# A change to a kernel

A Trainium2 kernel in raw Bass for eight cores. Each change is traced through the code before it is run; then its result is given, and at the end why.

## The inputs

From the reference program:

~~~python
kernel_name = 'mk_seq_postln_d1_jaxref_2048_860b9f'
def setup_inputs(seed: int = 0):
    np.random.seed(seed)
    _w = jnp.asarray
    def _L0_attn_setup():
        import jax, jax.numpy as jnp
        import numpy as np
        D_INNER = 2048
        D_STATE = 16
        DT_RANK = 128
        BATCH = 2
        SEQLEN = 2048
        key = jax.random.key(seed)
        ks = jax.random.split(key, 5)
        x = jax.random.normal(ks[0], (BATCH, SEQLEN, D_INNER), dtype=jnp.float32)
        x_proj_w = jax.random.normal(ks[1], (DT_RANK + 2 * D_STATE, D_INNER), dtype=jnp.float32) * (1.0 / np.sqrt(D_INNER))
        dt_proj_w = jax.random.normal(ks[2], (D_INNER, DT_RANK), dtype=jnp.float32) * (1.0 / np.sqrt(DT_RANK))
        dt_proj_b = jax.random.normal(ks[3], (D_INNER,), dtype=jnp.float32) * 0.1
        a_init = jnp.broadcast_to(jnp.arange(1, D_STATE + 1, dtype=jnp.float32)[None, :], (D_INNER, D_STATE))
        A_log = jnp.log(a_init)
        D_param = jnp.ones((D_INNER,), dtype=jnp.float32)
        return {'x': x, 'x_proj_w': x_proj_w, 'dt_proj_w': dt_proj_w, 'dt_proj_b': dt_proj_b, 'A_log': A_log, 'D_param': D_param}
    _L0_attn_in = _L0_attn_setup()
    def _L0_ffn_setup():
        import jax, jax.numpy as jnp
        import numpy as np
        EPS = 1e-07
        CURVATURE = 1.0
        MAX_NORM_RATIO = 0.99
        B, L, N, K = (4, 2048, 2048, 2048)
        def _ternary_init(key, n, k):
            rand = jax.random.normal(key, (n, k), dtype=jnp.float32)
            threshold = 0.5 * jnp.mean(jnp.abs(rand))
            return jnp.where(rand > threshold, 1.0, jnp.where(rand < -threshold, -1.0, 0.0)).astype(jnp.float32)
        key = jax.random.key(seed)
        kx, kw = jax.random.split(key)
        x = jax.random.normal(kx, (B, L, N), dtype=jnp.float32)
        weight = _ternary_init(kw, N, K)
        scale = jnp.full((K,), 1.0 / np.sqrt(N), dtype=jnp.float32)
        return {'x': x, 'weight': weight, 'scale': scale}
    _L0_ffn_in = _L0_ffn_setup()
    _d = {
        "L0_attn_x": _L0_attn_in["x"],
        "L0_attn_x_proj_w": _L0_attn_in["x_proj_w"],
        "L0_attn_dt_proj_w": _L0_attn_in["dt_proj_w"],
        "L0_attn_dt_proj_b": _L0_attn_in["dt_proj_b"],
        "L0_attn_A_log": _L0_attn_in["A_log"],
        "L0_attn_D_param": _L0_attn_in["D_param"],
        "L0_ffn_weight": _L0_ffn_in["weight"],
        "L0_ffn_scale": _L0_ffn_in["scale"],
    }
    _x0 = _d["L0_attn_x"]
    _d["L0_attn_x"] = jax.random.normal(jax.random.fold_in(jax.random.key(seed), 1), (8, 2048, 2048), dtype=_x0.dtype)
    del _x0
    return _d
~~~

## The kernel

This version passes the check below. Parts that the changes do not touch are left out, as marked.

~~~python
import numpy as np
import ml_dtypes
import concourse.bass as bass
import concourse.mybir as mybir
from concourse.bass_utils import run_bass_kernel_spmd
from contextlib import ExitStack
F32 = mybir.dt.float32
BF16 = mybir.dt.bfloat16
AF = mybir.ActivationFunctionType
ALU = mybir.AluOpType
L = 2048
DM = 2048
NST = 16
TL = 512
NCH = L // TL
NDT = DM // 128
NKT = 16
NTB = TL // 128
NP = NST // 2
STEPS = NDT * NP
NK = NCH * STEPS
NJ = NCH * NDT
# ... lines 23 to 25 left out
RD = 1.0 / DM
SEMS = (
    "const_in", "xpw_in", "dtw_in", "wc0", "wc1", "xq0", "xq1", "xq2",
    "xq3", "bct_in",
    "bc_scr", "ut0", "ut1", "ut2", "rt_in", "et0", "et1", "w0", "w1",
    "out_st", "memsets",
    "crep0", "crep2", "crep4", "crep6", "crep7", "ht0", "ht1", "ht2",
    "yt_mm", "bc_mm", "du_mm", "dpre_mm", "b_mm", "y_mm", "d_mm", "mean_mm",
# ... lines 34 to 46 stand in the diff
LAST = NCH - 1
S_MEAN = 10
S_MROW = 18
S_FFN = 13
S_RT = 13
S_SRR = (48, 52, 56, 60)
# ... lines 53 to 60 stand in the diff
S_BC = 90
S_DU = 106
S_XQ = (20, 30, 44, 74)
# ... lines 64 to 69 left out
P_STEP = 3
NR = 26
NG = 5
# ... lines 73 to 85 stand in the diff
    if tb is None:
        return base + ROWS.index(name) + 1
    return base + len(ROWS) + tb * len(PER_TB) + PER_TB.index(name) + 1
def n_last(name):
    return ROWS_LAST.index(name) + 1
# ... lines 91 to 94 left out
def r2_at(k, after):
    for c in range(LAST):
        for tb in range(NTB):
            if (c + 1) * STEPS + S_R2[tb] + after == k:
                return c, tb
    return None
# ... lines 101 to 104 left out
    return next(st for st in range(STEPS) if ffn_at(st) >= 17 * (kt + 1))
def partial_tiles():
    tiles = []
    for kt in range(NKT):
        st = P_FFN + sum(tiles) // P_STEP
        tiles.append(min((st - 16) // NP + 1, NDT - 2))
    return tiles
PART = partial_tiles()
def part_at(st):
# ... lines 114 to 123 stand in the diff
    return ("u_h", j + 1) if j < 2 else ("u", j - 1)
def gth(k):
    j, p = divmod(k, NP)
    return j * len(GP) + GP.index(p) + 1
class K:
    def build(s):
# ... lines 130 to 142 left out
        s.out_d = dr("out", [L, DM], F32, kind="ExternalOutput").ap()
        s.wbf_d = dr("wbf", [NKT, 128, NDT, 128], BF16, kind="Internal").ap()
        s.bcscr_d = dr("bcscr", [NP, 2 * TL], BF16, kind="Internal").ap()
        with ExitStack() as ctx:
            def sb(name, shape, dt):
                return ctx.enter_context(nc.sbuf_tensor(name, shape, dt))
# ... lines 149 to 156 left out
            s.eye_b = sb("eye_b", [128, 128], BF16)
            s.avg_b = sb("avg_b", [128, 128], BF16)
            s.sel_b = sb("sel_b", [128, 1], BF16)
            s.cw_scl = sb("cw_scl", [128, 1], F32)
            s.state = sb("state", [128, NDT, NST], BF16)
# ... lines 162 to 169 stand in the diff
            s.x_b = sb("x_b", [128, 24, TL], BF16)
            s.du_b = sb("du_b", [128, TL], BF16)
            s.bc32 = sb("bc32", [32, TL], BF16)
            s.bcT = sb("bcT", [128, NTB, 32], BF16)
            s.delta = sb("delta", [128, 3, TL], BF16)
            s.u_b = sb("u_b", [128, 2, TL], BF16)
            s.uT = sb("uT", [128, 3, NTB, 128], BF16)
            s.diagB = sb("diagB", [128, NP, NTB, 2, 128], BF16)
# ... lines 178 to 183 left out
            s.r_b = sb("r_b", [128, NR, TL], BF16)
            s.rT = sb("rT", [128, NTB, DM], BF16)
            s.w_sl = sb("w_sl", [128, 2, NDT, 128], BF16)
            s.e_k = sb("e_k", [128, 2, TL], BF16)
            s.eT = sb("eT", [128, NTB, DM], BF16)
            s.r2_b = sb("r2_b", [128, DM], F32)
            late_a = s.diagB[:].rearrange("p k b n t -> p (k b n t)"
                                          ).bitcast(F32)
# ... lines 192 to 198 stand in the diff
            s.ps_y = pb[:, 0:512]
# ... lines 200 to 206 stand in the diff
            s.sem = {nm: ctx.enter_context(nc.semaphore(nm)) for nm in SEMS}
            block = ctx.enter_context(nc.Block())
            block.sync(s.sync_program)
# ... lines 210 to 216 left out
    def part(s, kt):
        if kt == 15:
            return s.u_b[:].rearrange("p s t -> p (s t)").bitcast(F32)
        if kt in (9, 10):
            f = s.c_xpw[:].rearrange("p d r -> p (d r)").bitcast(F32)
            return f[:, (kt - 9) * TL:(kt - 8) * TL]
        if kt in (12, 13):
            f = s.c_dtw[:].bitcast(F32)
            return f[:, (kt - 12) * TL:(kt - 11) * TL]
        q = s.part_x(kt)
        return s.x_b[:, q:q + 2, :].rearrange("p s t -> p (s t)").bitcast(F32)
# ... lines 228 to 238 stand in the diff
        return s.C_rep[:, kt % NG, kt // NG % 2, :]
    def t(s, name):
        names = ("mean", "srr", "see", "r2sum", "r2sq", "lnq", "rq", "nmr",
                 "nm", "mm", "bq", "m2", "var", "ve", "epse", "lnve", "rs2",
                 "v2r", "v2", "lv", "v", "w", "num", "a", "d", "ld", "rd",
                 "f1", "o", "om", "lo", "ro", "f2", "ff", "srd", "w1",
                 "nm0", "sb", "ffe", "ffs", "mean2", "two", "arg", "c1")
        return s.tok[:, names.index(name), :]
    def sync_program(s, e):
        S = s.sem
# ... lines 249 to 257 left out
        for k in range(NK):
# ... lines 259 to 278 left out
            if c + 1 < NCH and st - (STEPS - 1) in GP:
                s.sync_crep(e, c + 1, st - (STEPS - 1))
            if 1 <= c < NCH and st + 1 in GP:
                s.sync_crep(e, c, st + 1)
            for g in range(NKT):
                if k == S_SUM - 4 + SUM_GAP * g:
# ... lines 285 to 316 stand in the diff
                e.wait_ge(S["e_ev"], n + 1)
                if kt == 0 and c > 0:
                    e.wait_ge(S["sq"], c * NTB)
                e.dma_start_transpose(
                    out=s.eT[:, :, kt * 128:(kt + 1) * 128],
                    in_=s.e_k[:, n % 2, :]
                ).then_inc(S["et1" if n % 2 else "et0"], 16)
    def sync_et_last(s, e, kt):
        S = s.sem
# ... lines 326 to 342 stand in the diff
        S = s.sem
        k = j * NP + TP[w]
# ... lines 345 to 352 left out
        S = s.sem
# ... lines 354 to 365 left out
    def sync_crep(s, e, c, p):
        S = s.sem
        if p == 0:
            e.wait_ge(S["bc_scr"], (c + 1) * 16)
        if c > 0:
            e.wait_ge(S["cmul"], gth(c * STEPS - NP + p))
# ... lines 372 to 375 left out
    def sync_ut(s, e, j):
        S = s.sem
        e.wait_ge(S[tile_u(j)[0]], tile_u(j)[1])
        if j >= 3:
            e.wait_ge(S["b_mm"], (j - 2) * NP)
# ... lines 381 to 387 stand in the diff
            e.wait_ge(S["r2"], c * NTB)
        e.dma_start_transpose(
            out=s.rT[:, :, i * 128:(i + 1) * 128],
            in_=s.r_b[:, (c * NDT + i) % NR, :]).then_inc(S["rt_in"], 16)
    def load_w(s, e, g):
        S = s.sem
# ... lines 394 to 398 left out
        if g >= NCH * NKT + 2:
            e.wait_ge(S["part_mm"], g - NCH * NKT - 1)
        elif g >= 2:
            e.wait_ge(S["ffn_mm"], g - 1)
        e.dma_start(out=s.w_sl[:, g % 2, 0:n, :],
                    in_=s.wbf_d[g % NKT, :, 0:n, :]
# ... lines 405 to 421 stand in the diff
        for q in range(4):
            s.gpsimd_x(e, 0, q)
# ... lines 424 to 428 left out
        for k in range(NK):
# ... lines 430 to 455 left out
            hit = r2_at(k, 5)
            if hit and hit[0] == LAST - 1:
                s.gpsimd_norm(e, hit[1])
# ... lines 459 to 466 stand in the diff
            e.wait_ge(S["d_mm"], (c * 4 + q - 6) * 4 + 4)
        j = c * NDT + q * 4
        xin = s.xT_d.rearrange("(dt p) l -> p dt l", p=128)[
            :, q * 4:q * 4 + 4, c * TL:(c + 1) * TL]
        e.dma_start(out=s.x_b[:, j % 24:j % 24 + 4, :], in_=xin
                    ).then_inc(S["xq%d" % q], 16)
    def tile_u(s, e, j, done):
        S = s.sem
# ... lines 475 to 480 left out
        e.tensor_tensor(s.u_b[:, j % 2, :], s.delta[:, j % 3, :],
                        s.x_slot(j), ALU.mult).then_inc(done, 1)
    def gpsimd_carry(s, e, j):
        S = s.sem
        e.wait_ge(S["a0"], j - NDT + 1)
        e.wait_ge(S["st_ev"], (j - NDT) * 2 + 2)
        if j - NDT >= 3:
            e.wait_ge(S["b_mm"], (j - 2) * NP)
# ... lines 489 to 493 left out
        S = s.sem
# ... lines 495 to 505 left out
    def diag_b(s, e, c, p, done):
        S = s.sem
        e.wait_ge(S["bct_in"], (c + 1) * 16)
        if c > 0:
            e.wait_ge(S["b_mm"], c * STEPS - NP + p + 1)
# ... lines 511 to 517 left out
        S = s.sem
# ... lines 519 to 527 left out
    def token_values(s, e, c, st):
        S = s.sem
        row = S["row"]
        t = s.t
        tt, ts = e.tensor_tensor, e.tensor_scalar
# ... lines 533 to 545 left out
        if st == S_V2:
            e.wait_ge(S["see"], (c + 1) * NTB)
            e.wait_ge(S["arow"], n_arow(c, "rs2"))
            tt(t("v2r"), t("see"), t("rs2"), ALU.mult).then_inc(row, 1)
# ... lines 550 to 552 left out
        if st == S_V2 + 2:
            e.wait_ge(S["arow"], n_arow(c, "w"))
            ts(t("num"), t("w"), -1.0, 1.0, ALU.mult, ALU.add
               ).then_inc(row, 1)
            ts(t("a"), t("v"), EPS_F, None, ALU.add).then_inc(row, 1)
            ts(t("w1"), t("w"), 1.0, None, ALU.add).then_inc(row, 1)
            after("w1")
            tt(t("d"), t("w1"), t("a"), ALU.mult).then_inc(row, 1)
        if st == S_V2 + 4:
            e.wait_ge(S["arow"], n_arow(c, "rd"))
            tt(t("f1"), t("num"), t("rd"), ALU.mult).then_inc(row, 1)
            after("f1")
            tt(t("o"), t("f1"), t("v"), ALU.mult).then_inc(row, 1)
            after("o")
            ts(t("om"), t("o"), EPS_F, None, ALU.max).then_inc(row, 1)
        if st == S_V2 + 6:
            e.wait_ge(S["arow"], n_arow(c, "ro"))
# ... lines 570 to 572 left out
            tt(t("ff"), t("f1"), t("f2"), ALU.mult).then_inc(row, 1)
    def token_mean(s, e, c, tb):
        row = s.sem["row"]
        t = s.t
        tt = e.tensor_tensor
        col = slice(tb, tb + 1)
# ... lines 579 to 581 left out
        e.wait_ge(row, n_row(c, "mm", tb))
        tt(t("bq")[:, col], t("epse")[:, col], t("mm")[:, col],
           ALU.subtract).then_inc(row, 1)
    def gpsimd_r2(s, e, c, tb):
        S = s.sem
        t = s.t
        row = S["row"]
# ... lines 589 to 595 stand in the diff
        e.tensor_scalar(t("nm0")[:, col], t("r2sum")[:, col], -RD, None,
                        ALU.mult).then_inc(row, 1)
        e.wait_ge(row, n_row(c, "nm0", tb))
        e.tensor_tensor(t("nm")[:, col], t("nm0")[:, col],
                        t("mean")[:, col], ALU.subtract).then_inc(row, 1)
        s.token_mean(e, c, tb)
    def gpsimd_norm(s, e, tb):
        S = s.sem
        t = s.t
        col = slice(tb, tb + 1)
        e.wait_ge(S["nmr"], n_a2(LAST - 1, tb))
# ... lines 607 to 627 stand in the diff
        for dt in range(NDT):
            if dt % 4 == 0:
# ... lines 630 to 633 left out
        e.wait_ge(S["du_ev"], 1)
        s.dpre_mm(e, 0, s.ps_f(1))
# ... lines 636 to 642 stand in the diff
            j, p = divmod(k, NP)
            if p == 0 and 2 <= j + 2 < NJ:
                s.tensor_dpre(e, j + 2)
            if 0 <= k + 1 < NK:
# ... lines 647 to 672 left out
    def tensor_dpre(s, e, j):
        S = s.sem
# ... lines 675 to 678 left out
        if dt == 3 and c > 0:
            e.wait_ge(S["mrow_ev"], c)
# ... lines 681 to 686 left out
        S = s.sem
# ... lines 688 to 701 left out
    def tensor_yt(s, e, k):
        S = s.sem
# ... lines 704 to 710 left out
        for tb in range(NTB):
            for n in range(2):
                mm = e.matmul(s.ps_y[:, tb * 128:(tb + 1) * 128],
# ... lines 714 to 717 left out
    def tensor_b(s, e, k):
        S = s.sem
# ... lines 720 to 730 left out
        for tb in range(NTB):
            for n in range(2):
                mm = e.matmul(
# ... lines 734 to 736 left out
            if tb == 0 and c > 0:
                if p == 0:
                    e.wait_ge(S["carry"], j - NDT + 1)
                e.matmul(s.ps_b[:, k % 2, 1, 0:1], s.eye_b[:],
                         s.carry[:, j % 3, p:p + 1], start=False, stop=True,
                         skip_group_check=True)
        mm.then_inc(S["b_mm"], 1)
    def tensor_misc(s, e, k, c, st):
        S = s.sem
# ... lines 746 to 770 left out
    def tensor_ffn(s, e, k, c, st):
        S = s.sem
        if c == 0 and st >= S_SUM and (st - S_SUM) % SUM_GAP == 0:
            g = (st - S_SUM) // SUM_GAP
            if g < NKT:
# ... lines 776 to 778 left out
                for dt in range(NDT):
                    mm = e.matmul(s.ps_f(g)[:, 0:128], s.avg_b[:],
# ... lines 781 to 806 left out
    def mrow_mm(s, e):
        for tb in range(NTB):
            e.matmul(s.ps_m[:, tb:tb + 1],
                     s.mean_b[:, tb * 128:(tb + 1) * 128],
                     s.sel_b[:, 0:1], start=True, stop=True,
                     skip_group_check=True).then_inc(s.sem["mrow_mm"], 1)
    def tensor_part(s, e, st):
        S = s.sem
        for m in range(part_at(st), part_at(st + 1)):
# ... lines 816 to 818 left out
            if i == 0:
                if kt < 2:
                    e.wait_ge(S["e_ev"], LAST * NKT - 1 + kt)
                else:
                    e.wait_ge(S["part_ev"], kt - 1)
                e.wait_ge(S["w1" if g % 2 else "w0"], (g // 2 + 1) * 16)
            if i == PART[kt] - 1:
                e.wait_ge(S["r_ev"], LAST * NDT + i + 1)
            mm = e.matmul(s.ps_f(kt), s.w_sl[:, g % 2, i, :],
                          s.r_b[:, (LAST * NDT + i) % NR, :],
                          start=(i == 0), stop=(i == PART[kt] - 1))
            if i == PART[kt] - 1:
                mm.then_inc(S["part_mm"], 1)
    def tensor_mean_last(s, e, dt):
        S = s.sem
        if dt == 0:
            e.wait_ge(S["sp_exp"], NJ)
        e.wait_ge(S["r_ev"], LAST * NDT + dt + 1)
# ... lines 837 to 839 left out
    def tensor_rest(s, e):
        S = s.sem
# ... lines 842 to 845 left out
        e.wait_ge(S["mean_ev"], NCH)
        s.ffn_mean(e, 0)
        s.ffn_mean(e, 1)
        s.mrow_mm(e)
        e.wait_ge(S["scan"], NK)
# ... lines 851 to 866 stand in the diff
            if kt < 2:
# ... lines 868 to 876 stand in the diff
        e.matmul(s.ps_late(kt), s.cw[:, kt, :], s.mean_b[:], start=False,
                 stop=True).then_inc(s.sem["ffn_mm"], 1)
    def scalar_program(s, e):
        S = s.sem
# ... lines 881 to 888 left out
        s.scalar_sp_exp(e, 0, s.ps_f(1))
        s.scalar_sp_ln(e, 0)
# ... lines 891 to 897 stand in the diff
            c, st = divmod(k, STEPS)
            j, p = divmod(k, NP)
            if k + 2 < NK:
                s.scalar_dae(e, k + 2)
            if p == 1 and j + 2 < NJ:
# ... lines 903 to 919 left out
            if c == 0 and st >= S_SUM + 2 and (st - S_SUM - 2) % SUM_GAP == 0:
                g = (st - S_SUM - 2) // SUM_GAP
                if g < NKT:
                    e.wait_ge(S["ffn_mm"], g + 1)
                    act(s.cw[:, g, :], s.ps_f(g)[:, 0:128], AF.Copy,
                        scale=s.cw_scl[:, 0:1]).then_inc(S["chi_ev"], 1)
# ... lines 926 to 932 left out
    def scalar_last(s, e):
        S = s.sem
        act = e.activation
        t = s.t
        for kt in range(NKT):
            if LAST * STEPS + part_done(kt) >= NK:
                s.scalar_part(e, kt)
# ... lines 940 to 960 stand in the diff
        act(t("lv"), t("v2"), AF.Ln).then_inc(S["arow_l"], 1)
        after("lv")
        act(t("v"), t("lv"), AF.Exp, scale=0.5).then_inc(S["arow_l"], 1)
        after("v")
        act(t("w"), t("v"), AF.Exp, scale=-2.0).then_inc(S["arow_l"], 1)
        e.wait_ge(S["row_t"], n_last("arg"))
        act(t("lnq"), t("arg"), AF.Ln).then_inc(S["arow_l"], 1)
# ... lines 968 to 975 stand in the diff
        if c > 0:
            e.wait_ge(S["bct_in"], c * 16)
# ... lines 978 to 980 left out
        S = s.sem
# ... lines 982 to 989 left out
        S = s.sem
# ... lines 991 to 993 left out
    def scalar_dae(s, e, k):
        S = s.sem
# ... lines 996 to 1001 left out
        e.activation(s.dae_x[:, k % 3, 0, :], s.delta[:, j % 3, :], AF.Exp,
                     scale=s.c_A[:, n:n + 1])
# ... lines 1004 to 1007 left out
        S = s.sem
# ... lines 1009 to 1022 left out
        S = s.sem
# ... lines 1024 to 1029 left out
    def scalar_r(s, e, j):
        S = s.sem
        e.wait_ge(S["d_mm"], j + 1)
        if j >= NR:
            old = (j - NR) // NDT
            e.wait_ge(S["ffn_mm"], (old + 2) * NKT)
            e.wait_ge(S["rt_in"], (old + 1) * NDT * 16)
        e.activation(s.r_b[:, j % NR, :], s.ps_y, AF.Copy
                     ).then_inc(S["r_ev"], 1)
    def scalar_part(s, e, kt):
        S = s.sem
        e.wait_ge(S["part_mm"], kt + 1)
        if kt < 4:
            e.wait_ge(S["d_mm"], LAST * NDT)
        elif kt in (9, 10):
            e.wait_ge(S["du_mm"], NCH * NDT)
            e.wait_ge(S["bc_mm"], NCH * NDT)
        elif kt in (12, 13):
            e.wait_ge(S["dpre_mm"], NJ)
        elif kt == 15:
            e.wait_ge(S["ut%d" % ((NJ - 2) % 3)], ((NJ - 2) // 3 + 1) * 16)
            e.wait_ge(S["ut%d" % ((NJ - 1) % 3)], ((NJ - 1) // 3 + 1) * 16)
        else:
            e.wait_ge(S["d_mm"], LAST * NDT + s.part_x(kt) + 2)
        e.activation(s.part(kt), s.ps_f(kt), AF.Copy,
                     scale=s.c_scl[:, kt:kt + 1]).then_inc(S["part_ev"], 1)
    def scalar_mean(s, e, c):
        S = s.sem
        e.wait_ge(S["mean_mm"], (c + 1) * NDT)
        e.wait_ge(S["ffn_mm"], (c + 1) * NKT)
        e.activation(s.mean_b[:], s.ps_m, AF.Copy).then_inc(S["mhi_ev"], 1)
    def scalar_mrow(s, e, c):
        S = s.sem
        e.wait_ge(S["mrow_mm"], (c + 1) * NTB)
        if c > 0:
            e.wait_ge(S["row"], n_row(c - 1, "var"))
        e.activation(s.t("mean"), s.ps_m[:, 0:NTB], AF.Copy
                     ).then_inc(S["mrow_ev"], 1)
    def scalar_srr(s, e, c, tb):
# ... lines 1069 to 1076 stand in the diff
        e.activation(s.r2_b[:], s.rT[:, tb, :], AF.Square,
                     accum_out=s.t("srr")[:, tb:tb + 1]).then_inc(S["srr"], 1)
    def scalar_tokens(s, e, c, st):
        S = s.sem
        act = e.activation
        t = s.t
        def after(name):
            e.wait_ge(S["arow"], n_arow(c, name))
        def after_row(name, tb=None):
# ... lines 1086 to 1090 left out
        for kt in range(NKT):
            if st == kt_done(kt):
                n = c * NKT + kt
                e.wait_ge(S["ffn_mm"], n + NKT + 1)
                if n >= 2:
                    e.wait_ge(S["et1" if n % 2 else "et0"], n // 2 * 16)
                act(s.e_k[:, n % 2, :], s.ps_f(n), AF.Copy,
                    scale=s.c_scl[:, kt:kt + 1]).then_inc(S["e_ev"], 1)
        for tb in range(NTB):
            col = slice(tb, tb + 1)
# ... lines 1101 to 1103 left out
            if st == S_SEE[tb]:
                if tb == 0:
                    e.wait_ge(S["et0"], (c + 1) * NKT // 2 * 16)
                    e.wait_ge(S["et1"], (c + 1) * NKT // 2 * 16)
                    e.wait_ge(S["srr"], (c + 1) * NTB)
                else:
                    e.wait_ge(S["see"], n)
                act(s.r2_b[:], s.eT[:, tb, :], AF.Square,
                    accum_out=t("see")[:, col]).then_inc(S["see"], 1)
        if st == S_VAR + 1:
            after_row("ve")
            act(t("lnve"), t("ve"), AF.Ln).then_inc(S["arow"], 1)
            after("lnve")
            act(t("rs2"), t("lnve"), AF.Exp, scale=-1.0
                ).then_inc(S["arow"], 1)
# ... lines 1119 to 1135 left out
    def scalar_r2(s, e, k):
        S = s.sem
        act = e.activation
        t = s.t
        def after_row(c, name, tb=None):
            e.wait_ge(S["row"], n_row(c, name, tb))
        hit = r2_at(k, 0)
        if hit:
            c, tb = hit
            after_row(c, "ff")
            act(s.eT[:, tb, :], s.eT[:, tb, :], AF.Copy,
                scale=t("ff")[:, tb:tb + 1],
                accum_out=t("r2sum")[:, tb:tb + 1]).then_inc(S["fe"], 1)
        if r2_at(k, 3):
            s.scalar_r2sq(e, *r2_at(k, 3))
        if r2_at(k, 4):
            c, tb = r2_at(k, 4)
            col = slice(tb, tb + 1)
            n = n_a2(c, tb)
            after_row(c, "bq", tb)
            e.wait_ge(S["sq"], n)
            act(t("lnq")[:, col], t("r2sq")[:, col], AF.Ln, scale=RD,
                bias=t("bq")[:, col]).then_inc(S["lnq"], 1)
            e.wait_ge(S["lnq"], n)
            act(t("rq")[:, col], t("lnq")[:, col], AF.Exp, scale=-0.5
                ).then_inc(S["rq"], 1)
            e.wait_ge(S["rq"], n)
            act(t("nmr")[:, col], t("nm")[:, col], AF.Copy,
                scale=t("rq")[:, col]).then_inc(S["nmr"], 1)
        hit = r2_at(k, 5)
        if hit and hit[0] < LAST - 1:
            c, tb = hit
            col = slice(tb, tb + 1)
            e.wait_ge(S["nmr"], n_a2(c, tb))
            act(s.r2_b[:], s.r2_b[:], AF.Identity,
                scale=t("rq")[:, col], bias=t("nmr")[:, col]
                ).then_inc(S["o_ev"], 1)
    def scalar_r2sq(s, e, c, tb):
        S = s.sem
        e.wait_ge(S["r2"], c * NTB + tb + 1)
        e.activation(s.eT[:, tb, :], s.r2_b[:], AF.Square,
                     accum_out=s.t("r2sq")[:, tb:tb + 1]
                     ).then_inc(S["sq"], 1)
    def vector_program(s, e):
# ... lines 1180 to 1188 stand in the diff
            e.memset(s.cw_scl[q:q + 1, :], -float(DM)
                     ).then_inc(S["memsets"], 1)
        e.wait_ge(S["a_exp"], 1)
# ... lines 1192 to 1218 left out
        S = s.sem
# ... lines 1220 to 1223 left out
    def vector_last(s, e):
        S = s.sem
        s.vector_mean(e, NCH)
        for kt in range(NKT):
            e.wait_ge(S["ffn_mm"], NCH * NKT + kt + 1)
            e.wait_ge(S["part_ev"], kt + 1)
            e.scalar_tensor_tensor(
                s.e_last(kt), s.ps_late(kt), s.c_scl[:, kt:kt + 1],
# ... lines 1232 to 1267 stand in the diff
        row = S["row_t"]
        e.wait_ge(S["mrow_ev"], NCH)
        e.tensor_tensor(t("m2"), t("mean"), t("mean"), ALU.mult
                        ).then_inc(row, 1)
        e.wait_ge(S["srr"], NCH * NTB)
        e.tensor_scalar(t("srd"), t("srr"), RD, None, ALU.mult
                        ).then_inc(row, 1)
        e.wait_ge(row, n_last("srd"))
        e.tensor_tensor(t("var"), t("srd"), t("m2"), ALU.subtract
                        ).then_inc(row, 1)
        e.wait_ge(row, n_last("var"))
        e.tensor_scalar(t("ve"), t("var"), EPS_LN, None, ALU.add
                        ).then_inc(row, 1)
        e.wait_ge(row, n_last("ve"))
        e.tensor_scalar(t("epse"), t("ve"), EPS_LN, None, ALU.mult
                        ).then_inc(row, 1)
        e.reciprocal(t("rs2"), t("ve")).then_inc(row, 1)
        e.wait_ge(row, n_last("epse"))
        e.tensor_tensor(t("sb"), t("srd"), t("epse"), ALU.add
                        ).then_inc(row, 1)
    def last_scale(s, e):
        S = s.sem
# ... lines 1290 to 1302 stand in the diff
        ts(t("num"), t("w"), -1.0, 1.0, ALU.mult, ALU.add).then_inc(row, 1)
        ts(t("a"), t("v"), EPS_F, None, ALU.add).then_inc(row, 1)
        e.wait_ge(row, n_last("a"))
        e.scalar_tensor_tensor(t("d"), t("w"), 1.0, t("a"), ALU.add,
                               ALU.mult).then_inc(row, 1)
        e.wait_ge(row, n_last("d"))
        e.reciprocal(t("rd"), t("d")).then_inc(row, 1)
        e.wait_ge(row, n_last("rd"))
        tt(t("f1"), t("num"), t("rd"), ALU.mult).then_inc(row, 1)
        e.wait_ge(row, n_last("f1"))
        tt(t("o"), t("f1"), t("v"), ALU.mult).then_inc(row, 1)
        e.wait_ge(row, n_last("o"))
        ts(t("om"), t("o"), EPS_F, None, ALU.max).then_inc(row, 1)
        e.wait_ge(row, n_last("om"))
        e.reciprocal(t("ro"), t("om")).then_inc(row, 1)
        e.wait_ge(row, n_last("ro"))
        ts(t("f2"), t("ro"), MAXN, 1.0, ALU.mult, ALU.min).then_inc(row, 1)
        e.wait_ge(row, n_last("f2"))
        tt(t("ff"), t("f1"), t("f2"), ALU.mult).then_inc(row, 1)
    def last_norm(s, e):
        S = s.sem
# ... lines 1324 to 1351 stand in the diff
        j, p = divmod(k, NP)
        if p % 4 == 0 and j > 0:
            e.wait_ge(S["st_ev"], min(j - 1, NJ - NDT - 1) * 2 + p // 4 + 1)
        if k >= NP and p in TP:
            e.wait_ge(S["ht%d" % TP.index(p)], j * 16)
# ... lines 1357 to 1359 left out
        e.wait_ge(S["b_mm"], k + 1)
# ... lines 1361 to 1364 left out
        e.tensor_tensor_scan(
# ... lines 1366 to 1368 left out
            init, ALU.mult, ALU.add).then_inc(S["scan"], 1)
# ... lines 1370 to 1405 left out
~~~

## The check

Each version is built for the chip and then run in the instruction-level simulator with its race detector on. The run must end, and the outputs must be finite and agree with the reference within bounds. A version can fail by a data race, a semaphore race, a deadlock, NaN or inf, wrong values, a read of memory that it has not written, or a refusal by the build. The simulator fills memory that was never written with NaN and refuses most reads of bytes that still belong to an earlier tile.

## Change 1, to the kernel above

~~~diff
--- before.py
+++ after.py
@@ -34,13 +34,13 @@
     "mrow_mm", "ffn_mm",
     "a_exp", "d1_add", "d0", "a0", "carry", "zero_col", "bc_ev", "du_ev", "sp_exp", "sp_ln", "dae", "st_ev",
     "r_ev", "mhi_ev", "mean_ev", "mrow_ev", "chi_ev", "cw_ev", "e_ev", "srr", "see",
-    "arow", "fe", "sq", "lnq", "rq", "se_mm", "sq_l", "arow_l", "t_a", "t_p",
-    "nmr", "o_ev", "o_ev_v", "cr_l",
+    "arow", "fe", "sq", "lnq", "rq", "sq_l", "arow_l",
+    "nmr", "o_ev", "o_ev_l",
     "a_neg", "diag_d", "diag_h", "diag", "diag_c", "scan", "row", "row_t", "r2",
     "cmul", "u_h", "u",
-    "part_mm", "part_ev", "wr0", "wr1", "wp0", "wp1", "wp2", "wp3",
-    "el0", "el1", "el2", "e_ev_v", "o_ev_p",
-)
+    "part_mm", "part_ev", "wr0", "wr1", "st_mm",
+    "et_l", "out_p", "x_l", "s_ev", "e_ev_v", "o_ev_p",
+) + tuple("wl%d" % kt for kt in range(2, 16))
 TP = (1, 3, 5)
 GP = (0, 2, 4, 6, 7)
 NTP = len(TP)
@@ -53,8 +53,7 @@
 S_VAR = 62
 S_SEE = (71, 74, 77, 80)
 S_V2 = 82
-RT_LAST = (120, 121, 121, 123, 123, 125, 125, 127, 127, 127, 127, 127, 128,
-           128, 129, 136)
+RT_LAST = (120, 121, 121, 123, 123, 125, 125)
 S_WR = 100
 S_R2 = (89, 98, 107, 116)
 FFN_STEP = 5
@@ -73,13 +72,11 @@
 ROWS = ("m2", "srd", "var", "ve", "epse", "v2r", "v2", "num", "a", "w1", "d",
         "f1", "o", "om", "f2", "ff")
 PER_TB = ("nm0", "nm", "mm", "bq")
-ROWS_LAST = ("m2", "srd", "var", "ve", "epse", "rs2", "sb", "sums", "v2r",
-             "v2", "num", "a", "d", "rd", "f1", "o", "om", "ro", "f2", "ff",
-             "ffe", "ffs", "mean2", "two", "mm", "q1", "q", "arg", "nmr",
-             "c1")
+ROWS_LAST = ("m2", "srd", "var", "ve", "epse", "rs2", "sb", "v2r", "v2",
+             "num", "a", "d", "rd", "f1", "o", "om", "ro", "f2", "ff", "ffe",
+             "ffs", "mean2", "two", "mm", "q1", "q", "arg", "nmr")
 AROWS_LAST = ("lv", "v", "w", "lnq", "rq")
-PIECES = ((0, 8), (8, 13), (13, 16))
-NPC = len(PIECES)
+ST_LAG = 2
 AROWS = ("lnve", "rs2", "lv", "v", "w", "ld", "rd", "lo", "ro")
 def n_row(c, name, tb=None):
     base = c * (len(ROWS) + NTB * len(PER_TB))
@@ -114,10 +111,8 @@
     return min(max(P_STEP * (st - P_FFN), 0), sum(PART))
 def part_done(kt):
     return P_FFN - (-sum(PART[:kt + 1]) // P_STEP)
-def rest_in(kt):
-    if kt < 2:
-        return "wr%d" % kt, 16
-    return "wp%d" % (kt % 4), (kt + 2) // 4 * 16
+def rest_at(kt):
+    return sum(NDT - PART[q] for q in range(4, kt))
 def mean_last(dt):
     return max(107 + dt, NP * dt + 17)
 def tile_u(j):
@@ -162,8 +157,7 @@
             s.cw = sb("cw", [128, NKT, 128], BF16)
             s.mean_b = sb("mean_b", [128, TL], BF16)
             s.tok = sb("tok", [128, 44, NTB], F32)
-            s.acc = sb("acc", [128, 2, NTB, NPC], F32)
-            s.sums = sb("sums", [128, 2, NTB], F32)
+            s.zero_b = sb("zero_b", [128, 3 * NTB], BF16)
             s.d0_f = sb("d0_f", [128, 1], F32)
             s.a0_f = sb("a0_f", [128, NP], F32)
             s.carry = sb("carry", [128, 3, NP], BF16)
@@ -192,7 +186,7 @@
             late_b = s.h[:].rearrange("p k n t -> p (k n t)").bitcast(F32)
             s.r2_late = (s.r2_b[:], late_a[:, 0:DM], late_a[:, DM:2 * DM],
                          late_b[:, 0:DM])
-            s.junk_late = late_b[:, DM:2 * DM]
+            s.prod = s.h[:, 4:8, :, :].rearrange("p k n t -> p (k n) t")
             pa = ctx.enter_context(nc.psum_tensor("pa", [128, 2048], F32))
             pb = ctx.enter_context(nc.psum_tensor("pb", [128, 2048], F32))
             s.ps_b = pa[:].rearrange("p (k n t) -> p k n t", k=2, n=2)
@@ -200,7 +194,7 @@
             s.ps_late = lambda kt: (
                 pb[:, 512 + kt % 6 * 512:1024 + kt % 6 * 512] if kt % 6 < 2
                 else pa[:, (kt % 6 - 2) * 512:(kt % 6 - 1) * 512])
-            s.ps_se = pb[:, 0:NTB]
+            s.ps_st = pb[:, 0:3 * NTB]
             s.ps_f = lambda g: pb[:, 512 + g % 2 * 512:1024 + g % 2 * 512]
             s.ps_m = pb[:, 1536:2048]
             s.ps_bc = pb[0:32, 1536:2048]
@@ -228,11 +222,26 @@
     def part_x(s, kt):
         return {0: 16, 1: 18, 2: 20, 3: 22, 4: 0, 5: 2, 6: 4, 7: 6, 8: 8,
                 11: 10, 14: 12}[kt]
-    def w_rest(s, kt):
-        if kt % 4 >= 2:
-            return s.w_sl[:, kt % 2, :, :]
-        q = 12 + 4 * (kt % 4)
-        return s.r_b[:, q:q + 4, :].rearrange("p s (d k) -> p (s d) k", k=128)
+    def w_rest(s, kt, dt):
+        if kt >= 4:
+            q = (rest_at(kt) + dt - PART[kt]) * 128
+            return s.diagB[:].rearrange("p k b n t -> p (k b n t)"
+                                        )[:, q:q + 128]
+        if kt >= 2:
+            return s.w_sl[:, kt % 2, dt, :]
+        q = 12 + 4 * kt + dt // 4
+        return s.r_b[:, q, dt % 4 * 128:dt % 4 * 128 + 128]
+    def w_rest_in(s, kt):
+        n = PART[kt]
+        if kt >= 4:
+            q = rest_at(kt) * 128
+            return s.diagB[:].rearrange("p k b n t -> p (k b n t)")[
+                :, q:q + (NDT - n) * 128].rearrange("p (d k) -> p d k", k=128)
+        if kt >= 2:
+            return s.w_sl[:, kt % 2, n:NDT, :]
+        q = 12 + 4 * kt
+        return s.r_b[:, q:q + 4, :].rearrange("p s (d k) -> p (s d) k", k=128
+                                              )[:, n:NDT, :]
     def e_last(s, kt):
         if kt < 2 * NG:
             return s.g[:, kt % NG, kt // NG, :]
@@ -285,32 +294,29 @@
                     s.load_w(e, g)
             if 0 < c < NCH:
                 s.sync_tokens(e, c - 1, st)
-            for i in range(NDT):
-                if k == LAST * STEPS + RT_LAST[i]:
-                    s.sync_rt(e, LAST, i)
+            for i, at in enumerate(RT_LAST):
+                if k == LAST * STEPS + at:
+                    s.transpose_r(e, LAST, i)
             if r2_at(k, 6) and c < LAST:
                 s.sync_out(e, *r2_at(k, 6))
-            if r2_at(k, 9) and c == LAST:
-                s.sync_out(e, *r2_at(k, 9))
-        for i in range(NDT):
-            if LAST * STEPS + RT_LAST[i] >= NK:
-                s.sync_rt(e, LAST, i)
+        for i in range(len(RT_LAST), NDT):
+            s.transpose_r(e, LAST, i)
         for kt in range(NKT):
             s.sync_et_last(e, kt)
         for i in range(2 * NTB):
             tb, half = divmod(i, 2)
             row = LAST * TL + tb * 128
             col = slice(half * DM // 2, (half + 1) * DM // 2)
-            e.wait_ge(S["o_ev_v"], i + 1)
+            e.wait_ge(S["o_ev_l"], i + 1)
             e.dma_start(out=s.out_d[row:row + 128, col],
-                        in_=s.r2_late[tb][:, col]
-                        ).then_inc(S["out_st"], 16)
-        e.wait_ge(S["out_st"], (LAST * NTB + 2 * NTB) * 16)
+                        in_=s.r2_late[tb][:, col]).then_inc(S["out_st"], 16)
+        e.wait_ge(S["out_p"], NTB * 16)
+        e.wait_ge(S["out_st"], (LAST - 1 + 2) * NTB * 16)
     def sync_tokens(s, e, c, st):
         S = s.sem
         i, off = divmod(st - S_RT, 2)
         if off == 0 and 0 <= i < NDT:
-            s.sync_rt(e, c, i)
+            s.transpose_r(e, c, i)
         for kt in range(NKT):
             if st == kt_done(kt):
                 n = c * NKT + kt
@@ -326,17 +332,13 @@
         e.wait_ge(S["e_ev_v"], kt + 1)
         if kt == 0:
             e.wait_ge(S["sq"], LAST * NTB)
-        pc = next(q for q in range(NPC) if kt < PIECES[q][1])
         e.dma_start_transpose(
             out=s.eT[:, :, kt * 128:(kt + 1) * 128], in_=s.e_last(kt)
-        ).then_inc(S["el%d" % pc], 16)
+        ).then_inc(S["et_l"], 16)
     def sync_out(s, e, c, tb):
         S = s.sem
         row = c * TL + tb * 128
-        if c == LAST - 1:
-            e.wait_ge(S["o_ev_p"], tb + 1)
-        else:
-            e.wait_ge(S["o_ev"], c * NTB + tb + 1)
+        e.wait_ge(S["o_ev"], c * NTB + tb + 1)
         e.dma_start(out=s.out_d[row:row + 128, :], in_=s.r2_b[:]
                     ).then_inc(S["out_st"], 16)
     def sync_ht(s, e, j, w):
@@ -381,7 +383,7 @@
         e.dma_start_transpose(out=s.uT[:, j % 3, :, :],
                               in_=s.u_b[:, j % 2, :]
                               ).then_inc(S["ut%d" % (j % 3)], 16)
-    def sync_rt(s, e, c, i):
+    def transpose_r(s, e, c, i):
         S = s.sem
         e.wait_ge(S["r_ev"], c * NDT + i + 1)
         if i == 0 and c > 0:
@@ -405,17 +407,15 @@
                     ).then_inc(S["w1" if g % 2 else "w0"], 16)
     def load_w_rest(s, e, kt):
         S = s.sem
-        n = PART[kt]
         if kt < 2:
             e.wait_ge(S["ffn_mm"], NCH * NKT)
             e.wait_ge(S["rt_in"], LAST * NDT * 16)
         elif kt < 4:
             e.wait_ge(S["part_mm"], NKT - 3 + kt)
         else:
-            e.wait_ge(S["ffn_mm"], NCH * NKT + kt - 3)
-        e.dma_start(out=s.w_rest(kt)[:, n:NDT, :],
-                    in_=s.wbf_d[kt, :, n:NDT, :]
-                    ).then_inc(S[rest_in(kt)[0]], 16)
+            e.wait_ge(S["b_mm"], NK)
+        e.dma_start(out=s.w_rest_in(kt), in_=s.wbf_d[kt, :, PART[kt]:NDT, :]
+                    ).then_inc(S["wr%d" % kt if kt < 2 else "wl%d" % kt], 16)
     def gpsimd_program(s, e):
         S = s.sem
         e.dma_start(out=s.c_xpw[:], in_=s.xpw_d).then_inc(S["xpw_in"], 16)
@@ -459,8 +459,16 @@
         s.gpsimd_cmul(e, NK - 1)
         for kt in range(2, NKT):
             s.load_w_rest(e, kt)
-        for tb in (1, 3):
-            s.norm_r(e, tb, S["t_p"])
+        for kt in range(NKT):
+            s.gpsimd_prod(e, kt)
+    def gpsimd_prod(s, e, kt):
+        S = s.sem
+        e.wait_ge(S["e_ev_v"], kt + 1)
+        if kt >= 4:
+            e.wait_ge(S["st_mm"], kt - 3)
+        e.tensor_tensor(s.prod[:, 4 + kt % 4, :], s.e_last(kt),
+                        s.r_b[:, (LAST * NDT + kt) % NR, :], ALU.mult
+                        ).then_inc(S["x_l"], 1)
     def gpsimd_x(s, e, c, q):
         S = s.sem
         if c * 4 + q >= 6:
@@ -589,7 +597,9 @@
         col = slice(tb, tb + 1)
         n = c * NTB + tb
         e.wait_ge(S["fe"], n + 1)
-        if n > 0:
+        if c == LAST - 1 and tb > 0:
+            e.wait_ge(S["out_p"], tb * 16)
+        elif n > 0:
             e.wait_ge(S["out_st"], n * 16)
         e.tensor_tensor(s.r2_b[:], s.eT[:, tb, :], s.rT[:, tb, :], ALU.add
                         ).then_inc(S["r2"], 1)
@@ -607,21 +617,10 @@
         e.tensor_scalar(s.r2_b[:], s.r2_b[:], t("rq")[:, col],
                         t("nmr")[:, col], ALU.mult, ALU.add
                         ).then_inc(S["o_ev_p"], 1)
-    def norm_r(s, e, tb, done):
-        S = s.sem
-        col = slice(tb, tb + 1)
-        scale, bias = s.t("rq")[:, col], s.t("nmr")[:, col]
-        e.wait_ge(S["rt_in"], NJ * 16)
-        e.wait_ge(S["row_t"], n_last("nmr"))
-        for half in range(2):
-            cols = slice(half * DM // 2, (half + 1) * DM // 2)
-            out, r = s.r2_late[tb][:, cols], s.rT[:, tb, cols]
-            if tb % 2 == 0:
-                e.activation(out, r, AF.Identity, scale=scale, bias=bias
-                             ).then_inc(done, 1)
-            else:
-                e.tensor_scalar(out, r, scale, bias, ALU.mult, ALU.add
-                                ).then_inc(done, 1)
+        row = (LAST - 1) * TL + tb * 128
+        e.wait_ge(S["o_ev_p"], tb + 1)
+        e.dma_start(out=s.out_d[row:row + 128, :], in_=s.r2_b[:]
+                    ).then_inc(S["out_p"], 16)
     def tensor_program(s, e):
         S = s.sem
         e.wait_ge(S["xpw_in"], 16)
@@ -636,7 +635,7 @@
         e.wait_ge(S["bc_ev"], 1)
         s.dpre_mm(e, 1, s.ps_m)
         e.wait_ge(S["const_in"], 80)
-        e.wait_ge(S["memsets"], 8)
+        e.wait_ge(S["memsets"], 9)
         e.wait_ge(S["diag_d"], NDT)
         for k in range(-1, NK + LAG):
             c, st = divmod(k, STEPS)
@@ -851,16 +850,27 @@
         for kt in range(2, NKT):
             s.ffn_rest(e, kt, PART[kt], NDT)
             s.ffn_mean(e, kt)
-        e.wait_ge(S["mrow_ev"], NCH)
-        for tb in range(NTB):
-            for kt in range(NKT):
-                if tb == 0:
-                    e.wait_ge(S["e_ev_v"], kt + 1)
-                mm = e.matmul(s.ps_se[:, tb:tb + 1],
-                              s.e_last(kt)[:, tb * 128:(tb + 1) * 128],
-                              s.avg_b[:, 0:1], start=(kt == 0),
+            if kt == 2:
+                e.wait_ge(S["mrow_ev"], NCH)
+                e.matmul(s.ps_st, s.eye_b[:], s.zero_b[:], start=True,
+                         stop=False, skip_group_check=True)
+            if kt >= ST_LAG:
+                s.sums_mm(e, kt - ST_LAG)
+        for kt in range(NKT - ST_LAG, NKT):
+            s.sums_mm(e, kt)
+    def sums_mm(s, e, kt):
+        S = s.sem
+        e.wait_ge(S["e_ev_v"], kt + 1)
+        for q, ap in enumerate((s.e_last(kt), s.prod[:, kt % 4, :],
+                                s.prod[:, 4 + kt % 4, :])):
+            if q > 0:
+                e.wait_ge(S["sq_l" if q == 1 else "x_l"], kt + 1)
+            for tb in range(NTB):
+                mm = e.matmul(s.ps_st[:, q * NTB + tb:q * NTB + tb + 1],
+                              ap[:, tb * 128:(tb + 1) * 128],
+                              s.avg_b[:, 0:1], start=False,
                               stop=(kt == NKT - 1), skip_group_check=True)
-        mm.then_inc(S["se_mm"], 1)
+        mm.then_inc(S["st_mm"], 1)
     def ffn_rest(s, e, kt, first, end):
         S = s.sem
         if first == PART[kt]:
@@ -868,9 +878,9 @@
                 e.wait_ge(S["part_ev"], NKT - 1 + kt)
             elif kt >= 6:
                 e.wait_ge(S["e_ev_v"], kt - 5)
-            e.wait_ge(S[rest_in(kt)[0]], rest_in(kt)[1])
+            e.wait_ge(S["wr%d" % kt if kt < 2 else "wl%d" % kt], 16)
         for dt in range(first, end):
-            e.matmul(s.ps_late(kt), s.w_rest(kt)[:, dt, :],
+            e.matmul(s.ps_late(kt), s.w_rest(kt, dt),
                      s.r_b[:, (LAST * NDT + dt) % NR, :],
                      start=(dt == PART[kt]), stop=False)
     def ffn_mean(s, e, kt):
@@ -891,7 +901,7 @@
         s.scalar_sp_exp(e, 1, s.ps_m)
         s.scalar_sp_ln(e, 1)
         e.wait_ge(S["a_neg"], 1)
-        e.wait_ge(S["memsets"], 8)
+        e.wait_ge(S["memsets"], 9)
         s.scalar_dae(e, 0)
         s.scalar_dae(e, 1)
         for k in range(NK):
@@ -940,21 +950,14 @@
         s.scalar_r(e, NJ - 1)
         s.scalar_mean(e, LAST)
         s.scalar_mrow(e, LAST)
-        for tb in range(NTB):
-            s.scalar_srr(e, LAST, tb)
-        for pc, (first, end) in enumerate(PIECES):
-            e.wait_ge(S["el%d" % pc], (end - first) * 16)
-            for tb in range(NTB):
-                n = pc * NTB + tb
-                if pc == 0 and tb == 0:
-                    e.wait_ge(S["srr"], NCH * NTB)
-                if n >= 2:
-                    e.wait_ge(S["sq_l"], n - 1)
-                act(s.r2_b[:, tb % 2 * 1024:tb % 2 * 1024
-                           + (end - first) * 128],
-                    s.eT[:, tb, first * 128:end * 128], AF.Square,
-                    accum_out=s.acc[:, 0, tb, pc:pc + 1]
-                    ).then_inc(S["sq_l"], 1)
+        for kt in range(NKT):
+            if kt < 2 * NTB and kt % 2 == 0:
+                s.scalar_srr(e, LAST, kt // 2)
+            e.wait_ge(S["e_ev_v"], kt + 1)
+            if kt >= 4:
+                e.wait_ge(S["st_mm"], kt - 3)
+            act(s.prod[:, kt % 4, :], s.e_last(kt), AF.Square
+                ).then_inc(S["sq_l"], 1)
         def after(name):
             e.wait_ge(S["arow_l"], AROWS_LAST.index(name) + 1)
         e.wait_ge(S["row_t"], n_last("v2"))
@@ -968,8 +971,13 @@
         after("lnq")
         act(t("rq"), t("lnq"), AF.Exp, scale=-0.5).then_inc(S["arow_l"], 1)
         after("rq")
-        s.norm_r(e, 0, S["t_a"])
-        s.norm_r(e, 2, S["t_a"])
+        e.wait_ge(S["row_t"], n_last("nmr"))
+        for i in range(2 * NTB):
+            tb, half = divmod(i, 2)
+            out = s.r2_late[tb][:, half * DM // 2:(half + 1) * DM // 2]
+            e.wait_ge(S["s_ev"], i + 1)
+            act(out, out, AF.Identity, scale=t("rq")[:, tb:tb + 1],
+                bias=t("nmr")[:, tb:tb + 1]).then_inc(S["o_ev_l"], 1)
     def scalar_bc(s, e, c):
         S = s.sem
         e.wait_ge(S["bc_mm"], (c + 1) * NDT)
@@ -1069,8 +1077,11 @@
         S = s.sem
         if tb == 0:
             e.wait_ge(S["rt_in"], (c + 1) * NDT * 16)
+            if c == LAST:
+                e.wait_ge(S["out_p"], NTB * 16)
+            elif c > 0:
+                e.wait_ge(S["out_st"], c * NTB * 16)
             if c > 0:
-                e.wait_ge(S["out_st"], c * NTB * 16)
                 e.wait_ge(S["row"], n_row(c - 1, "var"))
         else:
             e.wait_ge(S["srr"], c * NTB + tb)
@@ -1180,9 +1191,10 @@
         S = s.sem
         e.memset(s.dae_x[:, :, 1, 0:1], 0.0).then_inc(S["zero_col"], 1)
         e.memset(s.avg_b[:], RD).then_inc(S["memsets"], 1)
+        e.memset(s.zero_b[:], 0.0).then_inc(S["memsets"], 1)
         e.memset(s.sel_b[:], 0.0).then_inc(S["memsets"], 1)
         e.memset(s.cw_scl[:], 0.0).then_inc(S["memsets"], 1)
-        e.wait_ge(S["memsets"], 3)
+        e.wait_ge(S["memsets"], 4)
         for q in (0, 32):
             e.memset(s.sel_b[q:q + 1, :], 1.0).then_inc(S["memsets"], 1)
         for q in (0, 32, 64):
@@ -1232,36 +1244,8 @@
                 s.part(kt), ALU.mult, ALU.add).then_inc(S["e_ev_v"], 1)
             if kt == 9:
                 s.last_variance(e)
-            if kt >= 11 and kt < 15:
-                s.cross(e, 0, kt - 11)
-        for pc in (1, 2):
-            for tb in range(NTB):
-                s.cross(e, pc, tb)
         s.last_scale(e)
         s.last_norm(e)
-        for i in range(2 * NTB):
-            tb, half = divmod(i, 2)
-            cols = slice(half * DM // 2, (half + 1) * DM // 2)
-            e.wait_ge(S["t_p" if tb % 2 else "t_a"], tb // 2 * 2 + half + 1)
-            e.wait_ge(S["row_t"], n_last("c1"))
-            e.scalar_tensor_tensor(
-                s.r2_late[tb][:, cols], s.eT[:, tb, cols],
-                s.t("c1")[:, tb:tb + 1], s.r2_late[tb][:, cols],
-                ALU.mult, ALU.add).then_inc(S["o_ev_v"], 1)
-    def cross(s, e, pc, tb):
-        S = s.sem
-        first, end = PIECES[pc]
-        n = pc * NTB + tb
-        if tb == 0:
-            e.wait_ge(S["el%d" % pc], (end - first) * 16)
-            e.wait_ge(S["rt_in"], NJ * 16)
-        if n >= 2:
-            e.wait_ge(S["cr_l"], n - 1)
-        e.scalar_tensor_tensor(
-            s.junk_late[:, tb % 2 * 1024:tb % 2 * 1024 + (end - first) * 128],
-            s.eT[:, tb, first * 128:end * 128], 1.0,
-            s.rT[:, tb, first * 128:end * 128], ALU.mult, ALU.mult,
-            accum_out=s.acc[:, 1, tb, pc:pc + 1]).then_inc(S["cr_l"], 1)
     def last_variance(s, e):
         S = s.sem
         t = s.t
@@ -1290,13 +1274,10 @@
         t = s.t
         row = S["row_t"]
         ts, tt = e.tensor_scalar, e.tensor_tensor
-        e.wait_ge(S["sq_l"], NPC * NTB)
-        e.wait_ge(S["cr_l"], NPC * NTB)
-        e.tensor_reduce(s.sums[:].rearrange("p s b -> p (s b)"),
-                        s.acc[:].rearrange("p s b q -> p (s b) q"),
-                        mybir.AxisListType.X, ALU.add).then_inc(row, 1)
-        e.wait_ge(row, n_last("sums"))
-        tt(t("v2r"), s.sums[:, 0, :], t("rs2"), ALU.mult).then_inc(row, 1)
+        see = s.ps_st[:, NTB:2 * NTB]
+        e.wait_ge(S["st_mm"], NKT)
+        e.scalar_tensor_tensor(t("v2r"), see, float(DM), t("rs2"), ALU.mult,
+                               ALU.mult).then_inc(row, 1)
         e.wait_ge(row, n_last("v2r"))
         ts(t("v2"), t("v2r"), EPS_F * EPS_F, None, ALU.max).then_inc(row, 1)
         e.wait_ge(S["arow_l"], AROWS_LAST.index("w") + 1)
@@ -1324,28 +1305,36 @@
         t = s.t
         row = S["row_t"]
         tt, stt = e.tensor_tensor, e.scalar_tensor_tensor
-        e.wait_ge(S["se_mm"], 1)
+        mean_e, see, ser = (s.ps_st[:, q * NTB:(q + 1) * NTB]
+                            for q in range(3))
         e.wait_ge(row, n_last("ff"))
-        tt(t("ffe"), s.ps_se, t("ff"), ALU.mult).then_inc(row, 1)
-        tt(t("ffs"), s.sums[:, 0, :], t("ff"), ALU.mult).then_inc(row, 1)
+        tt(t("ffe"), mean_e, t("ff"), ALU.mult).then_inc(row, 1)
+        tt(t("ffs"), see, t("ff"), ALU.mult).then_inc(row, 1)
         e.wait_ge(row, n_last("ffe"))
         tt(t("mean2"), t("ffe"), t("mean"), ALU.add).then_inc(row, 1)
         e.wait_ge(row, n_last("ffs"))
-        stt(t("two"), s.sums[:, 1, :], 2.0, t("ffs"), ALU.mult, ALU.add
+        stt(t("two"), ser, 2.0, t("ffs"), ALU.mult, ALU.add
             ).then_inc(row, 1)
         e.wait_ge(row, n_last("mean2"))
         tt(t("mm"), t("mean2"), t("mean2"), ALU.mult).then_inc(row, 1)
         e.wait_ge(row, n_last("two"))
         tt(t("v2r"), t("two"), t("ff"), ALU.mult).then_inc(row, 1)
         e.wait_ge(row, n_last("q1"))
-        stt(t("v2"), t("v2r"), RD, t("sb"), ALU.mult, ALU.add
-            ).then_inc(row, 1)
+        tt(t("v2"), t("v2r"), t("sb"), ALU.add).then_inc(row, 1)
         e.wait_ge(row, n_last("q"))
         tt(t("arg"), t("v2"), t("mm"), ALU.subtract).then_inc(row, 1)
-        e.wait_ge(S["arow_l"], AROWS_LAST.index("rq") + 1)
-        stt(t("nmr"), t("mean2"), -1.0, t("rq"), ALU.mult, ALU.mult
-            ).then_inc(row, 1)
-        tt(t("c1"), t("ff"), t("rq"), ALU.mult).then_inc(row, 1)
+        e.wait_ge(S["et_l"], NKT * 16)
+        e.wait_ge(S["rt_in"], NJ * 16)
+        for i in range(2 * NTB):
+            tb, half = divmod(i, 2)
+            cols = slice(half * DM // 2, (half + 1) * DM // 2)
+            stt(s.r2_late[tb][:, cols], s.eT[:, tb, cols],
+                t("ff")[:, tb:tb + 1], s.rT[:, tb, cols], ALU.mult, ALU.add
+                ).then_inc(S["s_ev"], 1)
+            if i == 0:
+                e.wait_ge(S["arow_l"], AROWS_LAST.index("rq") + 1)
+                stt(t("nmr"), t("mean2"), -1.0, t("rq"), ALU.mult, ALU.mult
+                    ).then_inc(row, 1)
     def vector_scan(s, e, k):
         S = s.sem
         c = k // STEPS
~~~

### Trace

1. The hunks, in order.
   - SEMS: a dozen names go; o_ev_l, st_mm, et_l, out_p, x_l, s_ev and wl2..wl15 come.
   - RT_LAST is cut to 7 entries; ROWS_LAST loses sums and c1; rest_at is added.
   - acc and sums are replaced by zero_b; junk_late by prod in h; ps_se by ps_st, 12 columns of ps_y's bank.
   - w_rest for kt>=4 moves into diagB.
   - Sync: r transposes mostly after the loop, et_l for all e transposes of the last chunk, a new final count.
   - gpsimd: loads gated on b_mm, gpsimd_prod, chunk-2 output DMAs with out_p.
   - Tensor: zero matmul and sums_mm. Scalar: squares to prod, srr interleaved, final affine. Vector: cross removed, statistics read from PSUM.

2. Memsets. avg_b, zero_b, sel_b and cw_scl give 4, and the wait is 4. Then 2 for sel_b and 3 for cw_scl give 9. Tensor and scalar both wait for 9, so zero_b is written before its reader. SBUF falls: acc 96 bytes and sums 32 go, zero_b 24 comes.

3. Does prod overlap r2_late[3]? late_b is h as fp32; its first 2048 words are 4096 bf16, k 0..3 at 2x512 each. prod is k 4..7, eight slots of 512: scalar uses 0..3, gpsimd 4..7. Disjoint.

4. Are old readers of h finished? Scalar and gpsimd first write prod after e_ev_v>=1. That follows ffn_mm for the last chunk, issued by tensor after every y step. The y steps consume the cmul and transposed results, though their wait lines are left out. Slot reuse: kt=4 waits st_mm>=1, which sums_mm(0) gives after all 12 matmuls; kt=15 waits 12, from sums_mm(11), the same slot 3.

5. diagB as weight storage. Width is 8*4*2*128 = 8192 elements, 64 blocks. Does rest_at(16) fit? P_FFN is in left-out lines. Trying 70, PART is 7,8,8,8,9,9,9,10,10,11,11,11,12,12,13,13. From kt=4 the rests are 7,7,7,6,6,5,5,5,4,4,3,3 = 62 blocks. With 69 the sum would be 65. The old wait for kt=14, d_mm of 62, matches part_done(14)=120 under 70, where tile 13 is ready; 69 would put it at 117. The fit is thus plausible but the constant is not printed.

6. Overwrite order on diagB. `e.wait_ge(S["b_mm"], NK)` covers every tensor_b read, and those followed the diagonal writes. r2_late[1] and [2] also lie here; vector writes them only after st_mm>=16, when ffn_rest(15) is behind the last sums. PE matmuls complete in order. The wl waits are one semaphore per DMA at 16. kt=2,3 use w_sl after part_mm 15 and 16, the last readers of slots 0 and 1. kt=0,1 use r_b slots 12..19; last-chunk r is in 22..25 and 0..11.

7. ps_st. The bank was ps_y; the tensor waits mrow_ev NCH, an ACT instruction behind scalar_r(NJ-1), and tensor_mean_last had waited r_ev to 64. Could accumulation be wrong across 12 columns? One start=True matmul of zeros clears the bank and sets bits on all 12 columns; all later ones are start=False, so each adds. This matches the Trainium skill's PSUM page: for groups open at once in the same bank × quadrant, first_mm only on the first matmul issued there. Vector first reads after st_mm 16, with no later PE write, so no collision.

8. Deadlock among the five engines. Tensor after kt=2 needs e_ev_v 1, sq_l 1, x_l 1. gpsimd reaches prod(0) after loads that wait only part_mm and b_mm, both already due. Scalar first runs srr(0), which needs rt_in 1024 and out_p 64. Sync issues all r transposes before sync_et_last, needing only r_ev; gpsimd issued the outputs itself in the loop. Middle: at kt=9 vector waits srr 16. Scalar issues srr(3) at kt=6 after square 5, needing e_ev_v 6 and st_mm 2, met after tensor kt=5. Tensor kt=9 waits e_ev_v 4, and sums_mm(6) waits 7, both below 9. At kt=15 tensor waits e_ev_v 10; then sums 14 and 15 drain. No cycle.

9. Chunk-2 output. gpsimd_r2 with c=2: tb=0 waits out_st 128, eight DMAs; tb=1..3 wait out_p 16,32,48. Each DMA is issued after o_ev_p tb+1, so it reads normalized r2_b. Sync's `and c < LAST` uses the loop chunk, 3 at these steps, so no double store. Final out_st: 8+8 DMAs = 256, and (3-1+2)*4*16 = 256. srr(0) waits out_p 64 before touching r2_b.

10. Shared counters. et_l is waited only at its full 256; rt_in at 1024. Could chunk-3 transposes fill an earlier rt_in wait of 768? Transpose 0 of chunk 3 waits r2 12, which itself follows 768. Ordered.

11. Row counts. last_variance issues m2,srd,var,ve,epse,rs2,sb = 7. Then v2r through ff reach 19; ffe,ffs,mean2,two,mm,q1,q,arg reach 27; nmr is 28. List and issue order agree. Scalar waits nmr; vector's nmr waits rq, which waits arg, so there is no loop.

12. Values. avg_b is 1/DM. see times DM times rs2 restores the norm; two = 2*mean(e r)+ff*mean(e²), times ff plus sb, lacks the old RD correctly. The square and product are bf16, rounded independently per term and averaged over 2048. Product kt pairs e channel block kt with r slot (48+kt)%26, same channels and tokens. Final e*ff+r, then rq and -mean2*rq, is the same expression.

13. Operands. Each vector instruction on ps_st has one PSUM input. gpsimd_prod touches SBUF only. ACT rewrites its tile in place after s_ev i+1. Vector writes r2_b after srr 16. r2_late[3] has no live reader. The eight final DMAs wait o_ev_l.

14. Weighing: every traced order closes. The riskiest new access is the weight load into diagB, ordered by the b_mm wait of NK; its size rests on an unprinted constant that appears to leave two blocks. The forecast is a pass.

Verdict before the run: it passes the check (chance of passing: 82 in 100).

### Result

The version passed the check. It also gave the right result on a Trainium2 chip.

## Why change 1 passed

A near version failed with a data race:

~~~text
RaceCondition: Serialization hazard (transpose DMA then transpose DMA): the earlier instruction completes at semaphore $127 >= 1024 and engine Activation has only waited for $127 >= 1008 when the current instruction issues; two descriptor streams (different issuing engines or SWDGE queues) may have crossbar transposes in flight at the same time. On trn2 both complete with status ok while whole source rows can land in the wrong columns of both destinations. Make that engine wait for the value the earlier instruction completes at, its full completion count: a smaller count, or waiting only until the earlier instruction has issued, is not enough.
Earlier instruction:
[cut]
~~~

From that version to this one:

~~~diff
--- before.py
+++ after.py
@@ -55,6 +55,4 @@
 S_V2 = 82
 RT_LAST = (120, 121, 121, 123, 123, 125, 125)
-RT_SP = (7, 8, 9, 10)
-RT_ACT = (11, 12, 13)
 S_WR = 100
 S_R2 = (89, 98, 107, 116)
@@ -302,5 +300,5 @@
             if r2_at(k, 6) and c < LAST:
                 s.sync_out(e, *r2_at(k, 6))
-        for i in RT_SP + (NDT - 2, NDT - 1):
+        for i in range(len(RT_LAST), NDT):
             s.transpose_r(e, LAST, i)
         for kt in range(NKT):
@@ -950,6 +948,4 @@
             if LAST * STEPS + part_done(kt) >= NK:
                 s.scalar_part(e, kt)
-        for i in RT_ACT:
-            s.transpose_r(e, LAST, i)
         s.scalar_r(e, NJ - 1)
         s.scalar_mean(e, LAST)
@@ -1082,6 +1078,9 @@
         if tb == 0:
             e.wait_ge(S["rt_in"], (c + 1) * NDT * 16)
+            if c == LAST:
+                e.wait_ge(S["out_p"], NTB * 16)
+            elif c > 0:
+                e.wait_ge(S["out_st"], c * NTB * 16)
             if c > 0:
-                e.wait_ge(S["out_st"], c * NTB * 16)
                 e.wait_ge(S["row"], n_row(c - 1, "var"))
         else:
~~~

The easiest place to break is the issue of the last chunk's r transposes. The passing version issues all sixteen from sync: seven in the loop through `enumerate(RT_LAST)`, then nine through `for i in range(len(RT_LAST), NDT)`. The printed e and u transposes are issued from sync too, so they form one descriptor stream.

The near version sent 11, 12 and 13 from scalar through `for i in RT_ACT` and the rest from sync. `transpose_r` waits for `r_ev`, and for `r2` at i == 0, but never for another engine's transposes. The message reports Activation short of a full completion count, 1008 against 1024. The pair is cut and $127 is not named. `rt_in` ends at 64 * 16 = 1024, but no printed line waits for it at 1008. `vector_scan` waits for an `ht` semaphore at `j * 16`, which is 1008 at j = 63, so $127 is more likely one of `ht0` to `ht2`, and the earlier instruction a last h transpose issued from sync (inferred; the body of `sync_ht` is left out). The deciding rule, in the message and the Trainium skill's DMA page, is that a later transposing stream must wait for the earlier stream's full count.

The near version also made the last `scalar_srr` wait for `out_st` at 3 * 4 * 16 = 192. Chunks 0 and 1 give 128, chunk 2 goes to `out_p`, and the final stores need scalar's later work. It would likely have stalled (not run). `e.wait_ge(S["out_p"], NTB * 16)` replaces that wait and also guards `r2_b` from overwrite during chunk 2's stores.

The trace in hindsight. The forecast was right. Steps 8 and 9 carried it: they closed the engine cycle and the `out_p` count, which is the near version's second difference. Step 8 says that sync issues all r transposes, but no step checked the rule on two transposing streams, so the risk shown by the near run was not examined; step 10 checked only counts.

Step 8 is false in "needing only r_ev": transpose 0 of the last chunk also waits for `r2` at 12, as step 10 says. Step 12 is false in "restores the norm": `see` times DM times `rs2` is the squared norm, whose root comes from `scale=0.5`.

Step 5 rested on a guessed P_FFN of 70. Its 62 of 64 blocks recount correctly, and the pass supports the fit without proving the constant. Step 4 leaned on left-out wait lines.

To carry over. When a change moves crossbar transposes or spreads them over engines, list the issuing engine of each one and check that a later stream waits for the earlier stream's full completion count. When stores move to a new semaphore, recount every wait on the old one.
